# A change to a kernel

A Trainium2 kernel in raw Bass. Each change is traced through the code before it is run; then its result is given, and at the end why.

## The inputs

The reference program's inputs, by name, type and shape:

~~~text
x: float32 [4, 256, 256]
itok_BxS_13_99985: int32 [4, 256]
ctx_2048: float32 [4, 256, 256]
mask_BxSx4224_bf0: bool [4, 256, 528]
g_xattn: float32 [4]
g_ffn: float32 [4]
L0_ffn_router_w: float32 [64, 256]
L0_ffn_router_bias: float32 [64]
L0_ffn_gate_w: float32 [64, 64, 256]
L0_ffn_up_w: float32 [64, 64, 256]
L0_ffn_down_w: float32 [64, 256, 64]
L0_ffn_sh_gate_w: float32 [2, 256, 256]
L0_ffn_sh_up_w: float32 [2, 256, 256]
L0_ffn_sh_down_w: float32 [2, 256, 256]
L1_xattn_Wi: float32 [768, 16]
L1_xattn_bi: float32 [16]
L1_xattn_Wf: float32 [768, 16]
L1_xattn_bf: float32 [16]
L1_xattn_ln_scale: float32 [256]
L1_ffn_A: float32 [8, 64, 256]
L1_ffn_Bw: float32 [8, 256, 64]
L1_ffn_Wg: float32 [8, 256]
L2_xattn_wq: float32 [256, 256]
L2_xattn_wk: float32 [256, 256]
L2_xattn_wv: float32 [256, 256]
L2_xattn_wo: float32 [256, 256]
L2_ffn_w_gate: float32 [1024, 256]
L2_ffn_w_up: float32 [1024, 256]
L2_ffn_w_down: float32 [256, 1024]
L3_xattn_W_qkv: float32 [768, 256]
L3_xattn_W_o: float32 [256, 256]
L3_xattn_beta_q: float32 []
L3_xattn_beta_k: float32 []
L3_xattn_gate: float32 []
L3_xattn_log_tau: float32 []
L3_ffn_w1: float32 [1024, 256]
L3_ffn_w2: float32 [256, 1024]
~~~

## The kernel

This version passes the check below. Parts that the changes do not touch are left out, as marked.

~~~python
from contextlib import ExitStack
import concourse.bass as bass
from concourse import mybir
ALU = mybir.AluOpType
ACT = mybir.ActivationFunctionType
AX = mybir.AxisListType
F32 = mybir.dt.float32
BF16 = mybir.dt.bfloat16
F16 = mybir.dt.float16
I32 = mybir.dt.int32
U32 = mybir.dt.uint32
P = 128
B, S, D = 4, 256, 256
N = B * S
KD = D // P
TB = S // P
NT = N // P
E0, VOCAB = 4, 12500
PER = VOCAB // E0
E, K, F, CAP = 64, 4, 64, 32
SLOTS = E * CAP
ST = SLOTS // P
EP = P // CAP
SF = 512
NF = SF // P
NH, DH = 16, 16
# ... lines 27 to 31 left out
CLIP = 54
MAGIC = 12582912.0
FAR = 1048576.0
# ... lines 35 to 60 left out
def flamingo(nc, a, out):
    ctx = ExitStack()
    with ctx:
        def sb(name, shape, dt=F32):
            return ctx.enter_context(nc.sbuf_tensor(name, shape, dt))
        def sem(name):
            return ctx.enter_context(nc.semaphore(name))
        bank = [ctx.enter_context(nc.psum_tensor(f"bank{i}", [P, 512], F32)) for i in range(8)]
# ... lines 69 to 74 left out
        def pair(ap, n=TB):
            return ap.rearrange("p (j n) -> p j n", j=n)
        X = sb("X", [P, NT, D])
        HN = sb("HN", [P, NT, D])
        HT = sb("HT", [P, KD, N])
        CN = sb("CN", [P, NT, D])
# ... lines 81 to 84 left out
        onesb = sb("onesb", [P, P], BF16)
        before = sb("before", [P, P], BF16)
# ... lines 87 to 98 left out
        WK = sb("WK", [P, 4096])
        WK2 = sb("WK2", [P, 2048])
        SH = sb("SH", [P, 3072])
        ph = sb("ph", [P, 5120])
        def big_of(b, lo, hi):
            return ph[:, lo:hi] if b == B - 1 else big[:, 3072 * b + lo:3072 * b + hi]
        tokb = ar[:, 0:N].bitcast(I32)
        ge = ar[:, N:2 * N].bitcast(BF16).rearrange("p (i n) -> p i n", i=2)
        maskb = ar[:, 2 * N:4 * N].bitcast(BF16).rearrange("p (e n) -> p e n", e=E0)
        hm = [HM[:, 2048 * q:2048 * (q + 1)].rearrange("p (e k n) -> p e k n", e=E0, k=KD) for q in range(2)]
        gm = [WK[:, 2048 * q:2048 * (q + 1)].rearrange("p (e k n) -> p e k n", e=E0, k=KD) for q in range(2)]
        gz = [WK2[:, 1024 * q:1024 * q + 512] for q in range(2)]
        def logits(b):
            return bank[6][:, 0:TB * E] if b == 0 else bank[7][:, TB * E * (b - 1):TB * E * b]
        SG = pair(SH[:, 0:1024])
        SU = pair(SH[:, 1024:2048])
        SD = pair(SH[:, 2048:3072], NF)
        HS = pair(HM[:, 0:4096], NF)
# ... lines 117 to 143 stand in the diff
        slot = sb("slot", [P, NT, K], U32)
        SSL = pair(ph[:, 1536:2560], 2)
        xgt = [m[:, D * q:D * (q + 1)] for m in (ph[:, 2560:3584], WK[:, 2048:3072]) for q in range(4)]
        xgT = ph[:, 3584:4096].rearrange("p (q k n) -> p q k n", q=2, k=KD)
        sil = sb("sil", [P, 2, P])
        he = sb("he", [P, 2, 2, 2 * CAP])
        ye = pair(ph[:, 4096:5120], 4)
        G4 = [m.rearrange("p (k d) -> p k d", k=K) for m in (WK[:, 0:1024], WK[:, 1024:2048], ph[:, 0:1024], ph[:, 1024:2048])]
        RING = 6
        ew = [big[:, 1536 * q:1536 * (q + 1)] for q in range(RING)]
        egw = [pair(m[:, 0:512]) for m in ew]
        euw = [pair(m[:, 512:1024]) for m in ew]
        edw = [pair(m[:, 1024:1536]) for m in ew]
# ... lines 157 to 162 left out
        rows = pair(WK[:, 2048:4096], 8)
        IF = WK[:, 2048:2560]
        fgt = rows[:, 1, :]
        e1, lf, Fc = (rows[:, r, :] for r in range(2, 5))
        CG = WK[:, 2048 + 1280:2048 + 1792]
        cm, ga = rows[:, 5, :], rows[:, 6, :]
        nx = rows[:, 7, :]
        rest = big[:, 3072:3584]
        WU = big[:, 3584:3840]
        GC = ex[:].rearrange("p t e -> p (t e)")
# ... lines 173 to 178 left out
        V1 = HM[:, 0:NT * NH * 17].rearrange("p (t h c) -> p t h c", t=NT, c=17)
        VALUES = NT * NH * 17
# ... lines 181 to 185 left out
        heads_of = [ar[:, 0:TB * NH * 17], ph[:, 0:TB * NH * 17]]
        HR = [m.rearrange("p (j h c) -> p j h c", j=TB, c=17) for m in heads_of]
# ... lines 188 to 194 left out
        vmean = big[:, 5664:5664 + NT * NH]
# ... lines 196 to 201 left out
        JOBS = {0: ("turn", 1), 1: ("gates", 1), 3: ("state", 0), 5: ("turn", 2), 7: ("rows", 1), 8: ("turn", 3),
                9: ("gates", 2), 10: ("inter", 0), 12: ("state", 1), 13: ("heads", 0), 15: ("heads", 1),
                16: ("inter", 1), 17: ("rows", 2), 20: ("state", 2), 21: ("heads", 2), 23: ("heads", 3),
# ... lines 205 to 208 left out
        FIRST = [("turn", 0), ("gates", 0), ("rows", 0)]
        LAST = [("turn", B + 1), ("heads", 6), ("heads", 7)]
        ORDER = FIRST + [JOBS[at] for at in sorted(JOBS)] + LAST
# ... lines 212 to 230 left out
        HM1 = [pair(WK[:, 1024 * b:1024 * (b + 1)]) for b in range(B)]
# ... lines 232 to 236 left out
        cached = [ph[:, 3072:4096], ph[:, 4096:5120], big[:, 8192:9216], ph[:, 2048:3072]]
# ... lines 238 to 244 left out
        PT = [pair(WK[:, 1024 * b:1024 * (b + 1)], 4) for b in range(B)]
# ... lines 246 to 248 left out
        mix = sb("mix", [P, 4])
        alpha = sb("alpha", [P, 1])
        coef = sb("coef", [P, 1])
        cf2 = sb("cf2", [P, 1])
        SC = KT
        WR = VN
        EX3 = [pair(big_of(b, 1536, 2048)) for b in range(B)]
        P3 = [pair(big_of(b, 2048, 2560)) for b in range(B)]
        top3 = sb("top3", [P, B, TB, 8])
        RAW = [ar[:, 0:2048], ar[:, 2048:4096], big[:, 9216:11264], ar[:, 0:2048], ar[:, 2048:4096]]
        QWS = [m.bitcast(BF16) for m in (WK2[:, 0:1024], WK2[:, 1024:2048], big[:, 11264:12288], big[:, 9216:10240],
                                         big[:, 10240:11264])]
        QNAMES = ("q2g", "q2u", "q2d", "q3a", "q3b")
# ... lines 262 to 268 stand in the diff
        wrec = sb("wrec", [P, NQ])
        amax = sb("amax", [P, TB])
        sx = sb("sx", [P, NT])
        rq = sb("rq", [P, NT])
        fg = sb("fg", [P, NT, 2])
        XQT = HM[:, 1536:2560].bitcast(BF16).rearrange("p (b k n) -> p b k n", b=B, k=KD)
        am1 = sb("am1", [P, B])
        sh1 = sb("sh1", [P, B])
        rh1 = sb("rh1", [P, B])
        fy1 = sb("fy1", [P, B])
        H = [big_of(b, 0, 1024) for b in range(B)]
        GS = [big_of(b, 1024, 2048) for b in range(B)]
        HQT = [pair(big_of(b, 2560, 3072).bitcast(BF16), KI) for b in range(B)]
        names = ("s_vec s_const s_tanh s_lnvar s_lnrstd s_norm s_turned s_ht s_out s_xout "
                 "s_hm s_z s_silu s_gm s_y0 "
                 "s_lg s_nmax s_ex s_m s_count s_slot s_hsg s_ssl s_hs s_ysh s_xsh s_rows s_xgturned s_xgT "
# ... lines 285 to 300 left out
        GROUPS = {"x0": ["x0"], "x1": ["x1"], "x2": ["x2"], "x3": ["x3"], "g": ["g"], "tokb": ["tokb"],
                  "ctxT": ["ctxT"],
                  "router": ["router", "rbias"], "shared": ["sg", "su", "sd", "ctx"],
                  "small": ["wi", "wf", "lnsc", "mix", "lg"] + [f"{g}{b}" for g in ("bi", "bf") for b in range(B)],
# ... lines 305 to 312 left out
        def to_all(name, n):
            return a[name].rearrange("(o n) -> o n", o=1).broadcast_to([P, n])
        xd = a["x"].rearrange("(b j p) d -> b p j d", b=B, j=TB)
        DMAS = [("tokb", tokb, to_all("tok", N)),
                ("x0", X[:, 0:TB, :], xd[0]), ("g", gates8[:], to_all("g", 8)),
                ("x1", X[:, TB:2 * TB, :], xd[1]), ("ctxT", CT[:], rows_of("ctxT")),
                ("x2", X[:, 2 * TB:3 * TB, :], xd[2]), ("x3", X[:, 3 * TB:4 * TB, :], xd[3]),
                ("router", RW[:], rows_of("router")), ("rbias", rbias[:], to_all("router_bias", E)),
                ("sg", SG, rows_of("sg")), ("su", SU, rows_of("su")), ("sd", SD, rows_of("sd")),
                ("ctx", CN[:], rows_of("ctx"))]
        for g, (w, bi) in enumerate((("wi", "bi"), ("wf", "bf"))):
            DMAS.append((w, WIF[:, g, :, 0:NH], rows_of(w)))
            for b in range(B):
                DMAS.append((f"{bi}{b}", bif[32 * b:32 * b + NH, g:g + 1], a[bi].rearrange("(h o) -> h o", o=1)))
        DMAS += [("lnsc", lns[:], to_all("lnsc", D)), ("lg", LG[:], rows_of("lg")), ("mix", mix[:], to_all("mix", 4))]
# ... lines 328 to 343 left out
        def _(sp):
# ... lines 345 to 359 left out
            for w in range(PRE):
# ... lines 361 to 389 left out
            for v, (j, b) in enumerate(ends):
                sp.wait_ge(s["s_xout"], v + 1)
                sp.dma_start(od[TB * b + j], X[:, TB * b + j, :]).then_inc(s["s_out"], 16)
            sp.wait_ge(s["s_out"], 16 * NT)
        @block.gpsimd
        def _(pool):
            def ln_rstd(b, count):
                pool.wait_ge(s["s_lnvar"], count)
                pool.tensor_tensor(rstd[:, b, :], ve[:, b, :], neghalf[:, 0:TB], ALU.pow)\
                    .then_inc(s["s_lnrstd"], 1)
            def ln_rstds(l):
                for b in range(B):
                    ln_rstd(b, B * l + b + 1)
            pool.memset(zer[:], 0.0)
            pool.memset(WIF[:], 0.0)
            pool.memset(bif[:], 0.0).then_inc(s["s_wif0"], 1)
            pool.memset(identf[:], 0.0)
            pool.memset(onesf[:], 1.0)
# ... lines 408 to 419 stand in the diff
            pool.affine_select(out=bm[:], in_=bm[:], compare_op=ALU.is_ge, fill=0.0, base=0,
# ... lines 421 to 426 stand in the diff
            pool.affine_select(out=identf[:], in_=identf[:], compare_op=ALU.not_equal, fill=1.0, base=0,
                               pattern=[[-1, P]], channel_multiplier=1).then_inc(s["s_wif0"], 1)
            pool.wait_ge(s["s_wif0"], 3)
            pool.affine_select(out=bm[:], in_=bm[:], compare_op=ALU.is_ge, fill=0.0, base=DH - 1,
                               pattern=[[DH, NH // 2], [0, 17]], channel_multiplier=-1)
            pool.tensor_copy(identb[:], identf[:]).then_inc(s["s_const"], 1)
            ln_rstds(0)
            ln_rstds(1)
            def slots_in(t):
                if t >= 4:
                    pool.wait_ge(s_xg[t % 4], 16 * (t // 4))
                if t >= 8:
                    pool.wait_ge(s["s_xgturned"], t - 7)
# ... lines 440 to 443 left out
            pool.wait_ge(s["s_slot"], B + 1)
            for t in range(8):
                slots_in(t)
            def rounded(w):
                pool.wait_ge(s["s_wsc"], max(w - PRE + 2, 1))
# ... lines 449 to 452 left out
                pool.tensor_scalar(QWS[w], RAW[w], -MAGIC, 1.0, ALU.add, ALU.mult).then_inc(s["s_qw"], 1)
# ... lines 454 to 464 left out
            for t in range(NT):
# ... lines 466 to 472 left out
                for k in range(K):
                    pool.indirect_dma_start(out=G4[q][:, k, :], out_offset=None, in_=y_dram,
                                            in_offset=bass.IndirectOffsetOnAxis(slot[:, t, k:k + 1], 0),
# ... lines 476 to 483 left out
            def head_rows(b):
                pool.wait_ge(s["s_r16"], b + 1)
                pool.tensor_tensor(hh, HRJ[b % 2][:, :, 0:DH], rs.unsqueeze(2).broadcast_to([P, TB * NH, DH]), ALU.mult)\
                    .then_inc(s["s_hh"], 1)
                pool.wait_ge(s["s_hh"], 3 * b + 1)
                pool.tensor_tensor(pair(hhf), pair(hhf), lns[:].unsqueeze(1).broadcast_to([P, TB, D]), ALU.mult)\
                    .then_inc(s["s_hh"], 1)
                pool.wait_ge(s["s_hh"], 3 * b + 2)
                xs = X[:, TB * b:TB * (b + 1), :]
# ... lines 493 to 505 left out
        def _(dve):
# ... lines 507 to 511 left out
            def link(ins):
                dve.wait_ge(s["s_vec"], mark(ins))
            def xb(b):
                return X[:, TB * b:TB * (b + 1), :]
            def ln_stats(b):
                for j in range(TB):
                    last = dve.bn_stats(bnst[:, j, :], X[:, TB * b + j, :])
# ... lines 519 to 523 left out
            def ln_norm(b, count):
                dve.wait_ge(s["s_lnrstd"], count)
                for j in range(TB):
                    last = dve.tensor_scalar(HN[:, TB * b + j, :], X[:, TB * b + j, :], mv[:, b, j, 0:1],
# ... lines 528 to 531 left out
            dve.tensor_scalar(g1, tokb, float(PER), None, ALU.is_ge)
            dve.tensor_scalar(g2, tokb, float(2 * PER), None, ALU.is_ge)
            link(dve.tensor_scalar(maskb[:, 3, :], tokb, float(3 * PER), None, ALU.is_ge))
# ... lines 535 to 543 left out
            def masked(out_, in_, b):
                m = maskb[:, :, S * b:S * (b + 1)].unsqueeze(2).broadcast_to([P, E0, KD, S])
                i = in_.unsqueeze(1).broadcast_to([P, E0, KD, S])
# ... lines 547 to 565 left out
            for b in range(B + 1):
                if b < B:
                    masked_hidden(b)
                if b + 2 < B:
                    masked_in(b + 2)
                if b >= 1:
                    dve.wait_ge(s["s_y0"], b)
                    add_gated(b - 1, bank_b(b - 1)[:], 0)
                    ln_stats(b - 1)
                if b >= 2:
                    ln_norm(b - 2, 1 * B + b - 2 + 1)
            ln_norm(B - 1, 1 * B + B - 1 + 1)
            landed(dve, "router")
# ... lines 579 to 610 stand in the diff
                for j in range(TB):
                    last = dve.tensor_tensor(ohx[:, K * j:K * (j + 1), :], oh[:, t0 + j],
                                             ex[:, t0 + j, :].unsqueeze(1).broadcast_to([P, K, E]), ALU.mult)
                link(last)
                link(dve.tensor_reduce(wk4[:].rearrange("p j k -> p (j k)"), ohx, AX.X, ALU.add))
                link(dve.tensor_reduce(wsum[:], wk4[:], AX.X, ALU.add))
                link(dve.reciprocal(wsum[:], wsum[:]))
                for j in range(TB):
                    last = dve.tensor_scalar(W4[:, t0 + j, :], wk4[:, j, :], wsum[:, j:j + 1], tg[:, 4:5],
                                             ALU.mult, ALU.mult)
                link(last)
                link(dve.scalar_tensor_tensor(out=W4[:, t0:t1, :], in0=slotf[:, t0:t1, :], scalar=float(SLOTS),
                                              in1=W4[:, t0:t1, :], op0=ALU.is_lt, op1=ALU.mult))
            def places(b):
# ... lines 625 to 646 stand in the diff
                dve.tensor_tensor(HS[:, f, 512 * c:512 * (c + 1)], SSL[:, i % 2, :], bank[3 + q][:],
                                  ALU.mult).then_inc(s["s_hs"], 1)
            route(0)
# ... lines 650 to 655 stand in the diff
            dve.tensor_copy(rowid[:], bank[7][:, 384:384 + ST]).then_inc(s["s_slot"], 1)
            for i in range(B, 2 * NF):
                shared_hidden(i)
            landed(dve, "small")
            dve.tensor_tensor(WIF[:, :, KD:2 * KD, :], WIF[:, :, KD:2 * KD, :], WIF[:, :, 2 * KD:3 * KD, :], ALU.add)\
                .then_inc(s["s_wif"], 1)
            link(dve.tensor_scalar(lns[:], lns[:], tg[:, 1:2], None, ALU.mult))
            dve.wait_ge(s["s_const"], 1)
            dve.tensor_reduce(pm[:, 0:1], bm[:, 0::2, 0], AX.X, ALU.add)
            link(dve.tensor_reduce(pm[:, 1:2], bm[:, 1::2, 0], AX.X, ALU.add))
            link(dve.tensor_tensor(selc[:], identb[:, 0:NH], identb[:, 32:32 + NH], ALU.add))
            link(dve.tensor_tensor(selc[:], selc[:], identb[:, 64:64 + NH], ALU.add))
            dve.tensor_copy(sel[:], selc[:].unsqueeze(2).broadcast_to([P, NH, P])).then_inc(s["s_sel"], 1)
            def weight_scales(w0, w1):
                w = slice(w0, w1)
                link(dve.tensor_tensor(wsc[:, w], wt[:, 2 * w0:2 * w1:2], wt[:, 2 * w0 + 1:2 * w1:2], ALU.add))
                link(dve.tensor_scalar(wsc[:, w], wsc[:, w], 1.0 / (NI * D), 1e-5, ALU.mult, ALU.add))
                dve.reciprocal(wrec[:, w], wsc[:, w]).then_inc(s["s_wsc"], 1)
            def add_shared(b):
                dve.wait_ge(s["s_ysh"], b + 1)
                dve.scalar_tensor_tensor(out=xb(b), in0=pair(bank[6 + b % 2][:]), scalar=tg[:, 4:5], in1=xb(b),
                                         op0=ALU.mult, op1=ALU.add).then_inc(s["s_xsh"], 1)
            for t in range(ST):
                q = t % 2
                dve.wait_ge(s["s_esil"], t + 1)
                if t >= 2:
                    dve.wait_ge(s["s_ey"], t - 1)
                for h in range(2):
                    r = slice(F * h, F * (h + 1))
                    cols = slice(CAP * h, CAP * (h + 1))
# ... lines 686 to 691 stand in the diff
                    add_shared(t // (2 * TB) - 1)
                if t in SUMS_AT:
                    dve.wait_ge(s["s_xgT"], t + 1)
                    weight_scales(*SUMS_AT[t])
                if t >= ST - B:
                    n = t - (ST - B)
                    dve.memset(G4[n].rearrange("p k d -> p (k d)"), 0.0).then_inc(s["s_g0"], 1)
            add_shared(B - 1)
            def gathered(t):
                dve.wait_ge(s_gat[t % 4], 16 * K * (t // 4 + 1))
                for k in range(K):
                    last = dve.scalar_tensor_tensor(out=X[:, t, :], in0=G4[t % 4][:, k, :], scalar=W4[:, t, k:k + 1],
                                                    in1=X[:, t, :], op0=ALU.mult, op1=ALU.add)
                    if k < K - 1:
# ... lines 706 to 733 left out
            def centred_values():
# ... lines 735 to 737 left out
                link(dve.tensor_reduce(vmean, values, AX.X, ALU.add))
                dve.scalar_tensor_tensor(out=V1.rearrange("p t h c -> p (t h) c")[:, :, 0:DH],
                                         in0=vmean.unsqueeze(2).broadcast_to([P, NT * NH, DH]), scalar=-1.0 / DH,
                                         in1=values, op0=ALU.mult, op1=ALU.add).then_inc(s["s_v1"], 1)
            def weighted_values(b):
                dve.wait_ge(s["s_v1"], 1)
                dve.wait_ge(s["s_ones"], 1)
                dve.wait_ge(s["s_freea"], read_before(job("rows", min(b, 2)))[1])
                weights = ATN[:, 0, 32 * b:32 * b + NH].unsqueeze(2).broadcast_to([P, NH, 17])
                dve.tensor_tensor(pair(VP, NH), V1[:, TB * b], weights, ALU.mult).then_inc(s["s_vp"], 1)
            def block_states(b):
                dve.wait_ge(s["s_job"], job("state", b) + 1)
                half = NH // 2 * 17
                dve.tensor_tensor(pair(BD), pair(job_bank("state", b)[:, 0:2 * half]),
                                  bm[:].rearrange("p h c -> p (h c)").unsqueeze(1).broadcast_to([P, 2, half]),
                                  ALU.mult).then_inc(s["s_freev"], 1)
            def earlier_part(b):
                dve.wait_ge(s["s_job"], job("inter", b) + 1)
                weights = ATN[:, 1, 32 * b:32 * b + NH].unsqueeze(2).broadcast_to([P, NH, 17])
                dve.tensor_tensor(pair(T1[b % 2], NH), pair(job_bank("inter", b)[:, 0:NH * 17], NH), weights, ALU.mult)\
                    .then_inc(s["s_freev"], 1)
            def heads_sum(b):
# ... lines 760 to 763 left out
                sums = HR[b % 2][:, :, :, DH]
                link(dve.scalar_tensor_tensor(out=pair(ab[:]), in0=sums, scalar=-1.0, in1=sums, op0=ALU.mult,
# ... lines 766 to 769 left out
            def heads_var(b):
                rows_in = HRJ[b % 2][:, :, 0:DH]
                link(dve.tensor_tensor(sq, rows_in, rows_in, ALU.mult))
                link(dve.tensor_reduce(vs[:], sq, AX.X, ALU.add))
# ... lines 774 to 799 left out
            for i in range(4 * NO):
                o, g, b, at = i // 4, i % 4, i // 8, i % 8
# ... lines 802 to 844 left out
            def add_scaled(b, src):
                for j in range(TB):
                    t = TB * b + j
                    last = dve.scalar_tensor_tensor(out=X[:, t, :], in0=src[:, D * j:D * (j + 1)],
                                                    scalar=sum2[:, b, j:j + 1], in1=X[:, t, :], op0=ALU.mult,
                                                    op1=ALU.add)
                link(last)
            def quantise_tokens(b, f):
                t0, t1 = TB * b, TB * (b + 1)
                link(dve.tensor_reduce(amax[:], HN[:, t0:t1, :], AX.X, ALU.max, apply_absolute_value=True))
                if f == 0:
                    link(dve.tensor_scalar(sx[:, t0:t1], amax[:], 1.0 / 127.0, 1e-5, ALU.mult, ALU.add))
                else:
                    link(dve.tensor_scalar(sx[:, t0:t1], amax[:], 1e-5, 1.0 / 127.0, ALU.max, ALU.mult))
                for w in range(2 - f):
                    dve.tensor_scalar(fg[:, t0:t1, w], sx[:, t0:t1], wsc[:, 3 * f + w:3 * f + w + 1], None, ALU.mult)
                dve.reciprocal(rq[:, t0:t1], sx[:, t0:t1]).then_inc(s["s_qs"], 1)
            def hidden_scale(b, f):
                w = slice(b, b + 1)
                if f == 0:
                    link(dve.tensor_reduce(am1[:, w], H[b], AX.X, ALU.max, apply_absolute_value=True))
                    link(dve.tensor_scalar(sh1[:, w], am1[:, w], 1.0 / 127.0, 1e-5, ALU.mult, ALU.add))
                else:
                    link(dve.tensor_reduce(am1[:, w], GS[b], AX.X, ALU.max))
# ... lines 869 to 879 left out
            for step, b in PLAN["V"]:
# ... lines 881 to 884 left out
                if step == "route1":
                    dve.wait_ge(s["s_l1"], nth("T", ["route1"], step, b))
                    link(dve.tensor_copy(lg1[:, b], pair(bank_a(b)[:, 0:TB * E1])))
                    dve.tensor_reduce(nmax1[:, b], lg1[:, b], AX.X, ALU.max, negate=True)
# ... lines 889 to 892 left out
                    for j in range(TB):
                        last = dve.max_index(topi1[:, j, :], top1[:, j, :], lg1[:, b, j, :])
                    link(last)
                    link(dve.tensor_copy(pick1[:], topi1[:, :, 0]))
                    link(dve.tensor_tensor(MK[:, b], iota64[:, 0:E1].unsqueeze(1).broadcast_to([P, TB, E1]),
                                           pick1[:].unsqueeze(2).broadcast_to([P, TB, E1]), ALU.is_equal))
                if step == "low1":
# ... lines 900 to 902 left out
                    link(dve.tensor_tensor(MK[:, b], MK[:, b], sum1[:, b].unsqueeze(2).broadcast_to([P, TB, E1]),
                                           ALU.mult))
                    dve.wait_ge(s["s_ha"], nth("T", ["low1"], step, b))
                    for j in range(TB):
                        last = dve.tensor_tensor(pair(HM1[b][:, j, :], E1), pair(bank[2 * b + j][:], E1),
                                                 MK[:, b, j, :].unsqueeze(2).broadcast_to([P, E1, R1]), ALU.mult)
# ... lines 909 to 913 left out
                if step == "scores2":
                    dve.wait_ge(s["s_sc2"], nth("T", ["scores2"], step, b))
                    for j in range(TB):
                        last = dve.tensor_reduce(nmax2[:, b, j:j + 1], bank[2 * b + j][:], AX.X, ALU.max, negate=True)
# ... lines 918 to 942 left out
                if step in OUTS:
                    t = TB * b + step[1]
                    dve.wait_ge(s["s_yq"], nth("T", OUTS, step, b))
                    last = dve.scalar_tensor_tensor(out=X[:, t, :], in0=bank_b(b)[:, 0:D], scalar=fy1[:, b:b + 1],
                                                    in1=X[:, t, :], op0=ALU.mult, op1=ALU.add)
# ... lines 948 to 965 left out
                if step == "clip3":
# ... lines 967 to 978 left out
                    at = (CLIP - 1) % 8
                    for j in range(TB):
                        dve.wait_ge(s["s_vec"], done[j])
                        last = dve.scalar_tensor_tensor(out=P3[b][:, j, :], in0=SC[b][:, j, :],
                                                        scalar=top3[:, b, j, at:at + 1], in1=EX3[b][:, j, :],
                                                        op0=ALU.is_ge, op1=ALU.mult)
                    last.then_inc(s["s_p3"], 1)
                    dve.wait_ge(s["s_p3"], nth("V", ["clip3"], step, b))
                    link(dve.tensor_reduce(sum2[:, b], P3[b], AX.X, ALU.add))
# ... lines 988 to 994 left out
        def _(act):
# ... lines 996 to 998 left out
                act.wait_ge(s["s_turned"], u + 1)
                act.activation(HT[:, :, S * b:S * (b + 1)], pair(src[:]), ACT.Copy).then_inc(s["s_ht"], 1)
            landed(act, "g")
            act.activation(tg[:], gates8[:], ACT.Tanh).then_inc(s["s_tanh"], 1)
            for b in range(B):
                turned_copy(b, bank_a(b))
            for b in range(B):
                q = b % 2
                act.wait_ge(s["s_z"], b + 1)
                if b >= 2:
                    act.wait_ge(s["s_gm"], b - 1)
                act.activation(gz[q], bank_a(b)[:], ACT.Silu).then_inc(s["s_silu"], 1)
# ... lines 1011 to 1030 stand in the diff
                last = act.activation(junk[w][:, cols], RAW[w][:, cols], ACT.Abs,
# ... lines 1032 to 1040 stand in the diff
                    act.wait_ge(s["s_xgturned"], t + 1)
                    if t >= 2:
                        act.wait_ge(s["s_egu"], t - 1)
                    last = act.activation(xgT[:, q], pair(bank[q][:, 0:D]), ACT.Copy)
                    if t in SUMS_AT:
                        w0, w1 = SUMS_AT[t]
                        last = act.activation(wt[:, 2 * w0:2 * w1], bank[q][:, 400 + 2 * w0:400 + 2 * w1], ACT.Copy)
                    last.then_inc(s["s_xgT"], 1)
                if 1 <= t <= ST:
                    q = (t - 1) % 2
                    act.wait_ge(s["s_egu"], t)
                    if t >= 3:
                        act.wait_ge(s["s_he"], t - 2)
# ... lines 1054 to 1060 left out
                if t in ABS_AT:
                    magnitudes(*ABS_AT[t])
# ... lines 1063 to 1065 left out
            act.activation(mix[:, 3:4], mix[:, 3:4], ACT.Exp).then_inc(s["s_mixe"], 1)
# ... lines 1067 to 1069 left out
            for g in range(2):
                act.activation(GC[:, S * g:S * (g + 1)], bank[0][:, S * g:S * (g + 1)], ACT.Identity, bias=bif[:, g:g + 1])
# ... lines 1072 to 1074 left out
            for n, dst in enumerate([MKQ, WVO] + AC):
# ... lines 1076 to 1079 left out
            for h in range(2):
                magnitudes(4, h)
# ... lines 1082 to 1096 left out
            def log_rows(r):
# ... lines 1098 to 1101 left out
                act.activation(e1[p0:p1], e1[p0:p1], ACT.Exp, scale=-1.0).then_inc(s["s_e1"], 1)
                act.wait_ge(s["s_e1"], 2 * r + 2)
                act.activation(e1[p0:p1], e1[p0:p1], ACT.Ln, bias=1.0).then_inc(s["s_ln"], 1)
            def spread_rows(r):
                p0, p1 = PART[r]
                act.wait_ge(s["s_m1"], r + 1)
                act.activation(nx[p0:p1], Fc[p0:p1], ACT.Exp, scale=-1.0)
                act.activation(WU[p0:p1, 0:P], ga[p0:p1, 0:P], ACT.Exp, bias=nM[p0:p1])
                act.activation(WU[p0:p1, P:2 * P], cm[p0:p1, P:2 * P], ACT.Exp, scale=-1.0,
                               bias=cm[p0:p1, P - 1:P]).then_inc(s["s_nx"], 1)
# ... lines 1112 to 1116 left out
            def turned_rows(r):
                p0, p1 = PART[r]
                act.wait_ge(s["s_job"], job("rows", r) + 1)
                act.activation(ATN[:, :, p0:p1], pair(job_bank("rows", r)[:], 4)[:, :, 0:p1 - p0], ACT.Copy)\
                    .then_inc(s["s_freea"], 1)
            def decays(i):
# ... lines 1123 to 1125 left out
                act.activation(dcs[:, i % 2, :], bank[4 + i % 2][:], ACT.Exp).then_inc(s["s_dexp"], 1)
# ... lines 1127 to 1129 left out
            def heads_turned(b, t):
                act.wait_ge(s["s_job"], job("heads", TB * b + t) + 1)
                if b == 1:
                    act.wait_ge(s["s_gx"], NT)
# ... lines 1134 to 1144 left out
            for i in range(4 * NO):
                o, b, at = i // 4, i // 8, i % 8
# ... lines 1147 to 1168 left out
            for step, b in PLAN["S"]:
                if step in TURNS:
                    turned_copy(2 * B + nth("T", TURNS, step, b) - 1, bank_b(b) if step == "turn1" else bank_a(b), b)
                if step == "route1":
                    act.wait_ge(s["s_nm1"], nth("V", ["route1"], step, b))
                    for j in range(TB):
                        last = act.activation(ex1[:, b, j, :], lg1[:, b, j, :], ACT.Exp, bias=nmax1[:, b, j:j + 1],
# ... lines 1176 to 1188 left out
                if step == "scores2":
                    act.wait_ge(s["s_nm2"], nth("V", ["scores2"], step, b))
                    for j in range(TB):
                        last = act.activation(PR[b][:, j, :], bank[2 * b + j][:], ACT.Exp, bias=nmax2[:, b, j:j + 1],
# ... lines 1193 to 1198 left out
                if step in QUANTS:
                    act.wait_ge(s["s_qs"], nth("V", QUANTS, step, b))
                    for t in range(TB * b, TB * (b + 1)):
                        last = act.activation(HN[:, t, :], HN[:, t, :], ACT.Identity, bias=magic[:, 0:1],
                                              scale=rq[:, t:t + 1])
                    last.then_inc(s["s_xf"], 1)
                if step in QTURNS:
                    act.wait_ge(s["s_qt"], nth("T", QTURNS, step, b))
                    act.activation(XQT[:, b], pair(bank_a(b)[:]), ACT.Identity, bias=magic[:, 1:2])\
# ... lines 1208 to 1221 left out
                if step in ROUNDS:
# ... lines 1223 to 1225 left out
                    act.activation(H[b], H[b], ACT.Identity, bias=magic[:, 0:1], scale=rh1[:, b:b + 1])\
                        .then_inc(s["s_hr"], 1)
                if step in HTURNS:
                    for h in range(2):
                        act.wait_ge(s["s_hqt"], 2 * nth("T", HTURNS, step, b) - 1 + h)
                        last = act.activation(HQT[b][:, 4 * h:4 * h + 4, :], pair(bank[2 * b + h][:], 4), ACT.Identity,
                                              bias=magic[:, 1:2])
# ... lines 1233 to 1240 left out
                if step == "clip3":
                    act.wait_ge(s["s_m3"], nth("V", ["scores3"], "scores3", b))
                    act.activation(EX3[b], SC[b], ACT.Exp).then_inc(s["s_ex3"], 1)
# ... lines 1244 to 1250 left out
        def _(pe):
# ... lines 1252 to 1292 left out
            for b in range(B):
                pe.wait_ge(s["s_ht"], B + b + 1)
                for j in range(TB):
                    for k in range(KD):
                        last = pe.matmul(logits(b)[:, E * j:E * (j + 1)], tokens(b, j, k), RW[:, k, :],
                                         start=(k == 0), stop=(k == KD - 1))
                if b in (0, B - 1):
                    last.then_inc(s["s_lg"], 1)
            landed(pe, "shared")
            def shared_in(i):
                c, f, q = i // NF, i % NF, i % 3
                if i >= 3:
                    pe.wait_ge(s["s_hs"], i - 2)
                for w, bk in ((SG, 0), (SU, 3)):
                    for k in range(KD):
                        last = pe.matmul(bank[bk + q][:], w[:, k, P * f:P * (f + 1)],
                                         HT[:, k, 512 * c:512 * (c + 1)], start=(k == 0), stop=(k == KD - 1))
                last.then_inc(s["s_hsg"], 1)
            def counts(b):
# ... lines 1312 to 1321 stand in the diff
                for t in range(TB * b, TB * (b + 1)):
                    for k in range(K):
                        for q in range(EP):
                            last = pe.matmul(bank[7][CAP * q:CAP * (q + 1), 384:384 + ST],
                                             ohn[:, t, CAP * k:CAP * (k + 1)], oh[:, t, k, q::EP],
                                             start=(t + k == 0), stop=(t == NT - 1 and k == K - 1),
# ... lines 1328 to 1346 stand in the diff
            def experts_turn(t):
                q = t % 2
                pe.wait_ge(s_xg[t % 4], 16 * (t // 4 + 1))
                if t >= 2:
                    pe.wait_ge(s["s_xgT"], t - 1)
                for k in range(KD):
                    last = pe.transpose(bank[q][:, P * k:P * (k + 1)], xgt[t % 8][:, P * k:P * (k + 1)], identf[:])
                if t in SUMS_AT:
                    w0, w1 = SUMS_AT[t]
                    pe.wait_ge(s["s_asum"], w1)
                    last = pe.matmul(bank[q][:, 400 + 2 * w0:400 + 2 * w1], onesf[:], asum[:, 2 * w0:2 * w1],
                                     start=True, stop=True)
                last.then_inc(s["s_xgturned"], 1)
            def experts_in(t):
# ... lines 1361 to 1365 left out
                for w, at in ((egw[t % RING], 0), (euw[t % RING], P)):
                    for i in range(2):
                        for k in range(KD):
                            last = pe.matmul(bank[2 + q][:, at + 64 * i:at + 64 * (i + 1)],
# ... lines 1370 to 1381 left out
            def shared_out(t):
# ... lines 1383 to 1385 left out
                for f in range(NF // 2 * (t % 2), NF // 2 * (t % 2 + 1)):
                    last = pe.matmul(bank[6 + b % 2][:, D * j:D * (j + 1)],
                                     HS[:, f, S * b + P * j:S * b + P * (j + 1)], SD[:, f, :],
                                     start=(f == 0), stop=(f == NF - 1))
                if (t + 1) % (2 * TB) == 0:
                    last.then_inc(s["s_ysh"], 1)
            pe.wait_ge(s["s_hs"], 2 * NF)
# ... lines 1393 to 1400 left out
            def context_gates():
                for g in range(2):
                    for kt in range(KD):
                        for b in range(B):
                            last = pe.matmul(bank[0][32 * b:32 * (b + 1), S * g:S * (g + 1)], WIF[:, g, KD + kt, :],
                                             CT[:, kt, S * b:S * (b + 1)], start=(kt == 0), stop=(kt == KD - 1),
                                             skip_group_check=True)
# ... lines 1408 to 1423 left out
            def token_gates(r):
                dst = job_free("gates", r)
                pe.wait_ge(s["s_htc"], ROWB[r][-1] + 1)
                for g in range(2):
                    for k in range(KD):
                        for b in ROWB[r]:
                            last = pe.matmul(dst[32 * b:32 * (b + 1), S * g:S * (g + 1)], WIF[:, g, k, :],
                                             HT[:, k, S * b:S * (b + 1)], start=(k == 0), stop=(k == KD - 1),
                                             skip_group_check=True)
# ... lines 1433 to 1436 left out
            def rows_turn(r):
                p0, p1 = PART[r]
                dst = job_free("rows", r)
                pe.wait_ge(s["s_nx"], r + 1)
                for i, row in enumerate((WU[:, 0:P], WU[:, P:2 * P], nx[:, 0:P], nx[:, P:2 * P])):
                    last = pe.transpose(dst[:, P * i:P * i + p1 - p0], row[p0:p1], identf[p0:p1, p0:p1])
                last.then_inc(s["s_job"], 1)
            def exponents(i):
# ... lines 1445 to 1451 left out
                pe.matmul(dst[:], identb[:], future[:, 0:P].unsqueeze(1).broadcast_to([P, 4, P]), start=True, stop=True)
                for par in range(2):
                    pe.matmul(view[:, :, par, :], nsel[0:96, h + par, :], CMP[0:96, b, 0:S], start=False, stop=True,
                              skip_group_check=True)
                for t in range(TB):
                    last = pe.matmul(dst[:, S * t:S * (t + 1)], CMP[0:96, b, S + P * t:S + P * (t + 1)],
                                     sel[0:96, h:h + 2, :], start=False, stop=True, skip_group_check=True)
                last.then_inc(s["s_exps"], 1)
            def scores(i):
# ... lines 1461 to 1465 left out
                for t in range(TB):
                    for g in gs:
                        r = slice(32 * g, 32 * (g + 1))
# ... lines 1469 to 1473 left out
            def values(o, pg):
# ... lines 1475 to 1478 left out
                for t in range(TB):
                    for j in range(4):
                        h = 8 * k + 4 * pg + j
                        at = S * pg + P * t
                        last = pe.matmul(bank[6][32 * j:32 * (j + 1), at:at + P],
                                         HM[:, 17 * (NH * (TB * b + t) + h):17 * (NH * (TB * b + t) + h) + 32],
                                         pair(cs[:, 2 * pg + j // 2, :], 4)[:, 2 * t + j % 2, :], start=True, stop=True,
                                         skip_group_check=True)
# ... lines 1487 to 1541 left out
            for i in range(4 * NO):
                o, g, b, at = i // 4, i % 4, i // 8, i % 8
# ... lines 1544 to 1560 left out
                if kind == "rows":
# ... lines 1562 to 1570 left out
            for step, b in PLAN["T"]:
# ... lines 1572 to 1647 left out
                if step in INS:
# ... lines 1649 to 1658 left out
                    for dst, (w, n) in zip((bank_a(b), bank_b(b)), pairs):
                        for k in range(KD):
                            last = pe.matmul(dst[:], XQT[:, b, k, P * step[1]:P * (step[1] + 1)],
                                             QWS[w][:, NI * k + 512 * n:NI * k + 512 * (n + 1)],
# ... lines 1663 to 1671 left out
                if step in OUTS:
                    w = 2 if step[0] == "out2" else 4
                    pe.wait_ge(s["s_hqc"], nth("S", HTURNS, ("turn" + step[0][-1], step[1]), b))
                    for f in range(KI):
                        last = pe.matmul(bank_b(b)[:, 0:D], HQT[b][:, f, :], QWS[w][:, D * f:D * (f + 1)],
# ... lines 1677 to 1713 left out
def kernel(**inputs):
# ... lines 1715 to 1722 left out
    arrays = {
# ... lines 1724 to 1736 left out
        "lg": turned(i["L1_ffn_Wg"]),
# ... lines 1738 to 1751 left out
~~~

## The check

Each version is built for the chip and then run in the instruction-level simulator with its race detector on. The run must end, and the outputs must be finite and agree with the reference within bounds. A version can fail by a data race, a semaphore race, a deadlock, NaN or inf, wrong values, a read of memory that it has not written, or a refusal by the build. The simulator fills memory that was never written with NaN and refuses most reads of bytes that still belong to an earlier tile.

## Change 1, to the kernel above

~~~diff
--- before.py
+++ after.py
@@ -117,27 +117,24 @@
         RW = sb("RW", [P, KD, E])
         rbias = sb("rbias", [P, E])
         iota64 = sb("iota64", [P, E])
-        eoff = sb("eoff", [P, E])
         zer = sb("zer", [P, D])
-        lg = WK2[:, 512:1024].rearrange("p (b j e) -> p b j e", b=B, j=TB)
-        lgb = sb("lgb", [P, TB, E])
+        lg = WK2[:, 512:1024].rearrange("p (t e) -> p t e", e=E)
+        lgb = WK2[:, 0:512].rearrange("p (t e) -> p t e", e=E)
         top = sb("top", [P, TB, 8])
         topi = sb("topi", [P, TB, 8], U32)
-        pick = sb("pick", [P, 2, TB, K])
-        nmax = sb("nmax", [P, B, TB])
+        pick = sb("pick", [P, NT, K])
+        nmax = sb("nmax", [P, NT])
         ex = sb("ex", [P, NT, E])
         oh = ph[:, 0:1024].bitcast(BF16).rearrange("p (t k e) -> p t k e", t=NT, k=K)
         ohx = pair(ph[:, 1024:1536], TB * K)
-        chosen = sb("chosen", [P, NT, E], BF16)
-        earlier = sb("earlier", [P, NT + 1, E], BF16)
+        upto = sb("upto", [P, P], BF16)
         wk4 = sb("wk4", [P, TB, K])
         wsum = sb("wsum", [P, TB])
         W4 = sb("W4", [P, NT, K])
-        val = sb("val", [P, TB, E])
-        far = lgb
         slotf = sb("slotf", [P, NT, K])
         tokn = sb("tokn", [P, NT])
-        rank = sb("rank", [P, TB, K])
+        rank = sb("rank", [P, NT, K])
+        far = sb("far", [P, NT, K])
         rowid = sb("rowid", [P, ST], U32)
         ohn = WK[:, 2048:2560].bitcast(F16).rearrange("p (t n) -> p t n", t=NT)
         ohr = WK[:, 2560:2688].bitcast(F16).rearrange("p (i n) -> p i n", n=CAP)
@@ -262,7 +259,7 @@
         PRE = 3
         ABS_AT = {8: (3, 0), 9: (3, 1)}
         SUMS_AT = {1: (0, PRE), 12: (3, 4)}
-        junk = QWS[0:PRE] + [m.bitcast(BF16) for m in (WK[:, 1024:2048], WK[:, 3072:4096])]
+        junk = [ph[:, 4096:5120].bitcast(BF16)] + QWS[1:PRE] + [m.bitcast(BF16) for m in (WK[:, 1024:2048], WK[:, 3072:4096])]
         wt = sb("wt", [P, NW])
         asum = sb("asum", [P, NW])
         wsc = sb("wsc", [P, NQ])
@@ -408,12 +405,10 @@
             pool.memset(onesb[:], 1.0)
             pool.memset(future[:], 0.0)
             pool.memset(he[:], 0.0)
-            pool.memset(earlier[:, 0, :], 0.0)
             pool.memset(magic[:, 0:1], MAGIC)
             pool.memset(magic[:, 1:2], -MAGIC)
             pool.iota(iota64[:], [[1, E]], base=0, channel_multiplier=0, allow_small_or_imprecise_dtypes=True)
             pool.iota(tokn[:], [[P, NT]], base=0, channel_multiplier=1, allow_small_or_imprecise_dtypes=True)
-            pool.iota(eoff[:], [[CAP, E]], base=0, channel_multiplier=0, allow_small_or_imprecise_dtypes=True)
             pool.memset(bm[:], DH ** -0.5)
             pool.memset(neghalf[:], -0.5).then_inc(s["s_wif0"], 1)
             pool.wait_ge(s["s_wif0"], 2)
@@ -421,6 +416,8 @@
                                pattern=[[-DH, NH // 2], [0, 17]], channel_multiplier=1)
             pool.affine_select(out=before[:], in_=onesb[:], compare_op=ALU.is_gt, fill=0.0, base=0,
                                pattern=[[1, P]], channel_multiplier=-1)
+            pool.affine_select(out=upto[:], in_=onesb[:], compare_op=ALU.is_ge, fill=0.0, base=0,
+                               pattern=[[-1, P]], channel_multiplier=1)
             for c in range(2):
                 pool.affine_select(out=future[:, P * c:P * (c + 1)], in_=future[:, P * c:P * (c + 1)],
                                    compare_op=ALU.is_ge, fill=NEG, base=0, pattern=[[1, P]], channel_multiplier=-1)
@@ -579,32 +576,26 @@
             def route(b):
                 t0, t1 = TB * b, TB * (b + 1)
                 dve.wait_ge(s["s_lg"], min(b, 1) + 1)
-                q = b % 2
-                if b == 0:
-                    link(dve.tensor_copy(lg[:, 0], pair(logits(0))))
-                if b == 1:
-                    link(dve.tensor_copy(WK2[:, 640:1024], bank[7][:, 0:384]))
-                dve.tensor_tensor(lgb[:], lg[:, b], rbias[:].unsqueeze(1).broadcast_to([P, TB, E]), ALU.add)
-                link(dve.tensor_reduce(nmax[:, b], lg[:, b], AX.X, ALU.max, negate=True))
+                if b <= 1:
+                    rows = slice(0, TB) if b == 0 else slice(TB, NT)
+                    flat = WK2[:, 512 + E * rows.start:512 + E * rows.stop]
+                    link(dve.tensor_copy(flat, bank[6][:, 0:TB * E] if b == 0 else bank[7][:, 0:(NT - TB) * E]))
+                    link(dve.tensor_tensor(lgb[:, rows, :], lg[:, rows, :],
+                                           rbias[:].unsqueeze(1).broadcast_to([P, rows.stop - rows.start, E]), ALU.add))
                 for j in range(TB):
-                    last = dve.max(top[:, j, :], lgb[:, j, :])
-                last.then_inc(s["s_nmax"], 1)
-                dve.wait_ge(s["s_nmax"], b + 1)
+                    last = dve.max(top[:, j, :], lgb[:, t0 + j, :])
+                link(last)
                 for j in range(TB):
-                    last = dve.max_index(topi[:, j, :], top[:, j, :], lgb[:, j, :])
+                    last = dve.max_index(topi[:, j, :], top[:, j, :], lgb[:, t0 + j, :])
                 link(last)
-                link(dve.tensor_copy(pick[:, q], topi[:, :, 0:K]))
+                link(dve.tensor_copy(pick[:, t0:t1, :], topi[:, :, 0:K]))
                 for j in range(TB):
                     last = dve.tensor_tensor(oh[:, t0 + j], iota64[:].unsqueeze(1).broadcast_to([P, K, E]),
-                                             pick[:, q, j, :].unsqueeze(2).broadcast_to([P, K, E]), ALU.is_equal)
-                link(last)
-                with nc.allow_low_precision(reason="sums of at most 4 zeros and ones"):
-                    link(dve.tensor_reduce(chosen[:, t0:t1, :], oh[:, t0:t1].rearrange("p j k e -> p j e k"),
-                                           AX.X, ALU.add))
-                link(dve.tensor_tensor(earlier[:, t0 + 1, :], earlier[:, t0, :], chosen[:, t0, :], ALU.add))
-                dve.tensor_tensor(earlier[:, t0 + 2, :], earlier[:, t0 + 1, :], chosen[:, t0 + 1, :], ALU.add)\
-                    .then_inc(s["s_m"], 1)
+                                             pick[:, t0 + j, :].unsqueeze(2).broadcast_to([P, K, E]), ALU.is_equal)
+                last.then_inc(s["s_m"], 1)
                 dve.wait_ge(s["s_m"], b + 1)
+            def largest_logits():
+                dve.tensor_reduce(nmax[:], lg, AX.X, ALU.max, negate=True).then_inc(s["s_nmax"], 1)
             def pick_weights(b):
                 t0, t1 = TB * b, TB * (b + 1)
                 dve.wait_ge(s["s_ex"], b + 1)
@@ -625,22 +616,23 @@
                 t0, t1 = TB * b, TB * (b + 1)
                 dve.wait_ge(s["s_count"], b + 1)
                 cnt = pair(bank[6][:, 0:TB * E])
-                dve.tensor_scalar(far[:], cnt, float(CAP), FAR, ALU.is_ge, ALU.mult)
-                link(dve.tensor_tensor(val[:], cnt, eoff[:].unsqueeze(1).broadcast_to([P, TB, E]), ALU.add))
-                link(dve.tensor_tensor(val[:], val[:], far[:], ALU.add))
                 for j in range(TB):
                     last = dve.tensor_tensor(ohx[:, K * j:K * (j + 1), :], oh[:, t0 + j],
-                                             val[:, j, :].unsqueeze(1).broadcast_to([P, K, E]), ALU.mult)
+                                             cnt[:, j, :].unsqueeze(1).broadcast_to([P, K, E]), ALU.mult)
                 link(last)
-                link(dve.tensor_reduce(slotf[:, t0:t1, :].rearrange("p j k -> p (j k)"), ohx, AX.X, ALU.add))
-                link(dve.scalar_tensor_tensor(out=rank[:], in0=pick[:, b % 2], scalar=-float(CAP),
-                                              in1=slotf[:, t0:t1, :], op0=ALU.mult, op1=ALU.add))
-                ranks = rank[:].rearrange("p j k -> p (j k)").unsqueeze(2).broadcast_to([P, TB * K, CAP])
+                link(dve.tensor_reduce(rank[:, t0:t1, :].rearrange("p j k -> p (j k)"), ohx, AX.X, ALU.add))
+                ranks = rank[:, t0:t1, :].rearrange("p j k -> p (j k)").unsqueeze(2).broadcast_to([P, TB * K, CAP])
                 link(dve.tensor_tensor(ohr, iota64[:, 0:CAP].unsqueeze(1).broadcast_to([P, TB * K, CAP]), ranks,
                                        ALU.is_equal))
-                link(dve.tensor_tensor(ohn[:, t0:t1, :], ohr.rearrange("p (j k) n -> p j (k n)", j=TB),
-                                       tokn[:, t0:t1].unsqueeze(2).broadcast_to([P, TB, K * CAP]), ALU.mult))
-                dve.tensor_copy(slot[:, t0:t1, :], slotf[:, t0:t1, :]).then_inc(s["s_slot"], 1)
+                dve.tensor_tensor(ohn[:, t0:t1, :], ohr.rearrange("p (j k) n -> p j (k n)", j=TB),
+                                  tokn[:, t0:t1].unsqueeze(2).broadcast_to([P, TB, K * CAP]), ALU.mult)\
+                    .then_inc(s["s_slot"], 1)
+            def slots():
+                link(dve.tensor_scalar(far[:], rank[:], float(CAP), FAR, ALU.is_ge, ALU.mult))
+                link(dve.scalar_tensor_tensor(out=slotf[:], in0=pick[:], scalar=float(CAP), in1=rank[:], op0=ALU.mult,
+                                              op1=ALU.add))
+                link(dve.tensor_tensor(slotf[:], slotf[:], far[:], ALU.add))
+                link(dve.tensor_copy(slot[:], slotf[:]))
             def shared_hidden(i):
                 c, f, q = i // NF, i % NF, i % 3
                 dve.wait_ge(s["s_ssl"], i + 1)
@@ -650,6 +642,8 @@
             for b in range(B):
                 if b + 1 < B:
                     route(b + 1)
+                if b == 0:
+                    largest_logits()
                 places(b)
                 shared_hidden(b)
             dve.wait_ge(s["s_count"], B + 1)
@@ -686,6 +680,8 @@
                     last = dve.tensor_tensor(he[r, q, :, cols], pair(sil[:, q, :])[r, :, cols],
                                              pair(bank[2 + q][:, P:2 * P])[r, :, cols], ALU.mult)
                 last.then_inc(s["s_he"], 1)
+                if t == 0:
+                    slots()
                 if t < B:
                     pick_weights(t)
                 if t % (2 * TB) == 0 and t > 0:
@@ -1011,20 +1007,15 @@
             for b in range(B):
                 turned_copy(B + b, bank[b])
             def route_exp(b):
-                act.wait_ge(s["s_nmax"], b + 1)
-                for j in range(TB):
-                    last = act.activation(ex[:, TB * b + j, :], lg[:, b, j, :], ACT.Exp, bias=nmax[:, b, j:j + 1])
+                act.wait_ge(s["s_nmax"], 1)
+                for t in range(TB * b, TB * (b + 1)):
+                    last = act.activation(ex[:, t, :], lg[:, t, :], ACT.Exp, bias=nmax[:, t:t + 1])
                 last.then_inc(s["s_ex"], 1)
             def shared_silu(i):
                 act.wait_ge(s["s_hsg"], i + 1)
                 if i >= 2:
                     act.wait_ge(s["s_hs"], i - 1)
                 act.activation(SSL[:, i % 2, :], bank[i % 3][:], ACT.Silu).then_inc(s["s_ssl"], 1)
-            for i in range(2 * NF):
-                shared_silu(i)
-                if i == B:
-                    for b in range(B):
-                        route_exp(b)
             def magnitudes(w, h):
                 landed(act, QNAMES[w])
                 cols = slice(NI * h, NI * (h + 1))
@@ -1032,9 +1023,14 @@
                                       accum_out=asum[:, 2 * w + h:2 * w + h + 1])
                 if h == 1:
                     last.then_inc(s["s_asum"], 1)
-            for w in range(PRE):
-                for h in range(2):
-                    magnitudes(w, h)
+            for i in range(2 * NF):
+                shared_silu(i)
+                if i < PRE:
+                    for h in range(2):
+                        magnitudes(i, h)
+                if i == B:
+                    for b in range(B):
+                        route_exp(b)
             for t in range(ST + 2):
                 if t < ST:
                     q = t % 2
@@ -1312,10 +1308,17 @@
                 pe.wait_ge(s["s_m"], b + 1)
                 if b >= 1:
                     pe.wait_ge(s["s_slot"], b)
-                for j in range(TB):
-                    c = bank[6][:, E * j:E * (j + 1)]
-                    pe.matmul(c, before[:], chosen[:, TB * b + j, :], start=True, stop=False)
-                    last = pe.matmul(c, onesb[:], earlier[:, TB * b + j, :], start=False, stop=True)
+                t = TB * b
+                both = bank[6][:, 0:TB * E]
+                for k in range(K):
+                    pe.matmul(both, before[:], oh[:, t:t + TB, k, :], start=(b + k == 0), stop=True, skip_group_check=True)
+                    if b == 0:
+                        last = pe.matmul(bank[6][:, E:2 * E], onesb[:], oh[:, 0, k, :], start=False, stop=True,
+                                         skip_group_check=True)
+                    else:
+                        pe.matmul(both, onesb[:], oh[:, t - 1:t + 1, k, :], start=False, stop=True, skip_group_check=True)
+                        last = pe.matmul(both, upto[:], oh[:, t - TB:t, k, :], start=False, stop=True,
+                                         skip_group_check=True)
                 last.then_inc(s["s_count"], 1)
             def slot_rows(b):
                 pe.wait_ge(s["s_slot"], b + 1)
@@ -1328,19 +1331,19 @@
                                              skip_group_check=True)
                 if b == B - 1:
                     last.then_inc(s["s_count"], 1)
+            shared_in(0)
             counts(0)
-            shared_in(0)
+            shared_in(1)
             counts(1)
-            shared_in(1)
             slot_rows(0)
             shared_in(2)
             counts(2)
+            slot_rows(1)
             shared_in(3)
-            slot_rows(1)
             shared_in(4)
             counts(3)
+            slot_rows(2)
             shared_in(5)
-            slot_rows(2)
             slot_rows(3)
             shared_in(6)
             shared_in(7)
~~~

### Trace

1. Hunks in order.
- Declarations: `eoff`, `chosen`, `earlier` and `val` go. `lgb` moves to WK2[0:512]; `pick`, `nmax`, `rank` and `far` cover all NT=8 tiles; `upto` is new.
- `junk[0]` moves from QWS[0] (WK2[0:1024]) to ph[4096:5120].
- Pool drops the memset and iota for removed tensors and builds `upto`.
- `route` adds the bias in two batches and increments `s_m` on the last `oh` write. `largest_logits` increments `s_nmax` once.
- `places` ends at `ohn`. `slots()` makes `slotf` and `slot` later, at expert trip t=0.
- ACT: `route_exp` waits `s_nmax` 1; magnitudes run between the shared silus.
- PE: `counts` keeps running sums in bank 6, and the order of `shared_in`, `counts` and `slot_rows` changes.

2. Is `upto` the right mask? `before` keeps ones where n - p > 0, that is p < n. `upto` has pattern -1, multiplier 1, `is_ge`, so it keeps p >= n. Together they make `onesb`, with the diagonal in exactly one. The source `onesb` was set before `wait_ge(s_wif0, 2)`, and `upto` is made before the `identb` copy that increments `s_const`.

3. Are the sums right? For b=0 the column block j gets before·oh[j], and the E:2E block also gets ones·oh[0]. That is the rank within tiles 0 and 1. For b=1, t=2: block 0 held before(0); added are before(2), ones over oh[1], upto over oh[0]. The total is all(0)+all(1)+before(2). Block 1 held all(0)+before(1); added are before(3), ones over oh[2], upto over oh[1], total all(0)+all(1)+all(2)+before(3). For b=3, t=6: block 0 held all(<4)+before(4) and gains upto(4)+all(5)+before(6), giving all(<6)+before(6). The telescoping holds, and the numbers are small integers in fp32.

4. Do the written bits carry this? `start=(b + k == 0)` is true only for b=0, k=0, and that matmul covers columns 0:128, so both blocks have their bits set. The PSUM page states that one such first matmul clears the whole bank on the quadrants written. Any other start in bank 6 between counts would destroy the sums. `shared_in` uses bank[0+q] and bank[3+q], q=0..2, thus 0 to 5; `slot_rows` uses bank 7; `shared_out` reaches bank 6 only later. DVE only reads bank 6, so the partial sum survives.

5. Bank 6 reader against writer. Route(0) copies logits from bank 6 and is linked before `s_m` reaches 1; counts(0) waits for that. Places(0) reads `cnt` in the first multiplies, linked, then increments `s_slot` on `ohn`. Counts(1) waits `s_slot` 1, counts(3) waits 3. No overlap. Bank 7: route(1) copies columns 0:384 before places(0), and slot_rows(0) waits `s_slot` 1, so the read is finished.

6. Operand shapes. `oh[:, t:t+TB, k, :]` is [128,2,64] BF16 against a 128-column output; the printed `exponents` matmul also gives a 3-D moving operand to a flat bank. Its free size matches. The stationaries are BF16. In places only `cnt` is in PSUM and `oh` is in SBUF, so the one-PSUM-input warning is met.

7. `lgb` over WK2[0:512]: these are the bytes of gz[0] and QWS[0]. Route(0) waits `s_lg`, which follows `s_ht` for the normalised tokens, which follow the gated sums in the same DVE stream; gz is dead. Batch 0 writes tiles 0:2 and batch 1 writes 2:8, each linked, so route(2) and route(3) read written rows. Then Pool's rounded(0) overwrites both `lg` and `lgb`. It waits `s_wsc` 1, incremented at DVE trip t=1 after `s_xgT` 2, and ACT makes that increment after all `route_exp`. DVE has left `lgb` by then.

8. Could a magnitude clobber live `lg` now that it precedes `route_exp`? With junk[0] still in QWS[0] it would; it now writes ph[4096:5120]. `oh` is 0:1024, `ohx` 1024:1536, SSL 1536:2560, xgt 2560:3584, xgT 3584:4096, so none overlap. `ye` shares the bytes, but expert output depends on ACT's later `xgT` copies. Junk[1] is WK2[1024:2048], clear of `lg`; its former gz[1] was consumed before the last norms. Junk[2] is big[11264:12288], above the expert ring's end at 9216.

9. `nmax`: `largest_logits` comes after route(1), when all eight rows of `lg` are linked. It yields [128,8]. ACT's only wait is 1, and i==B=4 comes with that increment long reachable. One increment, one threshold.

10. Same-engine hazards in places. `ohn` now carries `s_slot` rather than a link, while the next places rewrites `ohr`. Between them lie linked DVE instructions of the following work, and the linked `ohx` and `rank` operations in places itself, so strict FIFO plus a wait on a later instruction covers the read. The `rank` slice is linked before `ranks` reads it. A rank of 32 or more matches nothing in iota 0:32, so dropping needs no FAR there.

11. Who writes `slot` and `slotf` before their readers? `slots()` runs at t==0 before pick_weights(0), which reads `slotf`. Values are 32·pick+rank, plus FAR when rank >= 32, equal to the old formula. Pool's final gathers read `slot`; its first wait `s_slot` B+1 now no longer covers it. The gathers also need the G4 buffers zeroed at t>=12, whose `s_g0` follows the linked slot copy on DVE. The Pool wait itself lies in lines left out. The expert output they gather also needs the `he` of the trips after 0.

12. Order of waits. PE: in0, counts0 (m1), in1, counts1 (m2, slot1), rows0, in2, counts2 (m3, slot2). DVE reaches places(1) after hidden(0), needing ssl1: ACT has in0 for that. Hidden(1) needs ssl2, which sits behind magnitudes(0), hence the q2g load. Rows1 needs slot2; in3 needs hs1; in4 hs2; counts3 needs m4 and slot3, given by places(2) after counts2. Rows2 slot3, in5 hs3, rows3 slot4 from places(3), in6 hs4. All are reachable. The q loads' own waits are left out; RAW[0:2] cover only `ar`, whose mask data is dead by then.

13. Moving shared_in(0) ahead of counts(0): banks 0 and 3 were last read by ACT's turned copies, and the logits loop waits `s_ht` up to 8. DVE's earlier gated reads precede those norms. Banks 1, 4, 2 and 5 follow the same chain.

14. Forecast: no fault follows from the printed lines. The riskiest new access is the accumulation onto bank 6 after a DVE read; `pe.wait_ge(s["s_slot"], b)` with the single start closes it. What remains open is the unseen wait on the q loads and on the final gather. A pass is expected.

Verdict before the run: it passes the check (chance of passing: 82 in 100).

### Result

The version passed the check. It also gave the right result on a Trainium2 chip.

## Why change 1 passed

A near version produced NaN or inf:

~~~text
NonfiniteError: bank0 has 1536 nan elements, 4.6875%
~~~

From that version to this one:

~~~diff
--- before.py
+++ after.py
@@ -1309,15 +1309,15 @@
                 if b >= 1:
                     pe.wait_ge(s["s_slot"], b)
-                for j in range(TB):
-                    t = TB * b + j
-                    parts = [(before, t)]
-                    if t >= 1:
-                        parts.append((onesb, t - 1))
-                    if b >= 1:
-                        parts.append((upto, t - TB))
-                    for n, (mask, u) in enumerate(parts):
-                        for k in range(K):
-                            last = pe.matmul(bank[6][:, E * j:E * (j + 1)], mask[:], oh[:, u, k, :],
-                                             start=(b + n + k == 0), stop=True, skip_group_check=True)
+                t = TB * b
+                both = bank[6][:, 0:TB * E]
+                for k in range(K):
+                    pe.matmul(both, before[:], oh[:, t:t + TB, k, :], start=(b + k == 0), stop=True, skip_group_check=True)
+                    if b == 0:
+                        last = pe.matmul(bank[6][:, E:2 * E], onesb[:], oh[:, 0, k, :], start=False, stop=True,
+                                         skip_group_check=True)
+                    else:
+                        pe.matmul(both, onesb[:], oh[:, t - 1:t + 1, k, :], start=False, stop=True, skip_group_check=True)
+                        last = pe.matmul(both, upto[:], oh[:, t - TB:t, k, :], start=False, stop=True,
+                                         skip_group_check=True)
                 last.then_inc(s["s_count"], 1)
             def slot_rows(b):
~~~

The fragile place is the running sum in bank 6. `counts` now keeps prefix counts there across batches, so columns 0:128 must keep their written bits from batch 0 onward. In the passing version `start=(b + k == 0)` is true for exactly one matmul, and that matmul covers both 64-column blocks. Every later matmul therefore adds. The masks telescope too: `before` plus `upto` equals all ones.

The near version used `start=(b + n + k == 0)` inside the `j` loop, so with b=0 it was true for j=0 and again for j=1. The PSUM page gives the rule: such a matmul clears the bits of the whole 2 KiB bank on its quadrants, but not the data. Block 0 was still right for batch 0. At b=1 its first matmul found clear bits and overwrote, so the `before` part of tile 0 was lost and later ranks in that block came out too low.

Low ranks put several tokens in one slot. `slot_rows` then sums their token numbers, and a sum can pass 1023, the last token number. The message fits that: 1536 is 4.6875% of 32768, the `bank[q][:, 0:D]` area of `experts_turn`, or six rows of 256. Likely six rows of the gathered tokens had an index out of range, were not fetched, and stayed unwritten NaN; the message names neither rows nor instruction.

The trace in hindsight. The forecast was right. Step 4 decided it: one start over columns 0:128, no other start in bank 6 between counts, and the whole-bank clearing rule cited. Step 3 supplied the arithmetic, which recounts correctly for b=0, 1 and 3. Steps 11 and 12 left the final gather's wait and the weight-load waits to omitted lines, and step 13 extended its bank argument to banks 1, 4, 2 and 5 without quoting the reads. The passing run and the right chip result show no failure from these, though they do not display the omitted waits.

To carry over. When accumulation groups in one PSUM bank are made to persist across batches, enumerate every matmul for which the start expression is true, and check that no second one clears the bank after a block that is still to be added to.
